# A change to a kernel

A Trainium2 kernel in raw Bass. Each change is traced through the code before it is run; then its result is given, and at the end why.

## The inputs

From the reference program:

~~~python
kernel_name = 'mk_flamingo_gated_d1_seqx_r4_d8b72b'
~~~

The reference program's inputs, by name, type and shape:

~~~text
x: float32 [8, 512, 256]
ctx_1024: float32 [8, 1024, 256]
g_xattn: float32 [1]
g_ffn: float32 [1]
L0_xattn_cos: float32 [1024, 32]
L0_xattn_sin: float32 [1024, 32]
L0_xattn_ln_lat_g: float32 [256]
L0_xattn_ln_lat_b: float32 [256]
L0_xattn_ln_ctx_g: float32 [256]
L0_xattn_ln_ctx_b: float32 [256]
L0_xattn_Wq: float32 [256, 1024]
L0_xattn_Wkv: float32 [256, 2048]
L0_xattn_Wo: float32 [1024, 256]
L0_xattn_bo: float32 [256]
L0_ffn_router_w: float32 [64, 256]
L0_ffn_correction_bias: float32 [64]
L0_ffn_up_w: float32 [64, 256, 128]
L0_ffn_down_w: float32 [64, 128, 256]
L0_ffn_shared_up_w: float32 [256, 512]
L0_ffn_shared_down_w: float32 [512, 256]
~~~

## The kernel

This version passes the check below. Parts that the changes do not touch are left out, as marked.

~~~python
from contextlib import ExitStack
import concourse.bass as bass
from concourse import mybir
ALU = mybir.AluOpType
ACT = mybir.ActivationFunctionType
F32 = mybir.dt.float32
FR = mybir.dt.float32r
P = 128
B, N, S, D = 8, 512, 1024, 256
H, DH = 16, 64
PAIRS = H // 2
NT = N // P
ST = S // P
C2 = D // P
EPS = 1e-5
CH = 2 * N
# ... lines 17 to 19 left out
def f32(ap):
    return ap.bitcast(F32)
class Persistent:
    def __init__(self, nc, ctx):
        def sb(name, shape, dt=F32):
            return ctx.enter_context(nc.sbuf_tensor(name, shape, dt))
        self.ident = sb("ident", [P, P])
        self.x1 = sb("x1", [P, B * NT, D])
# ... lines 28 to 31 left out
        self.gates = sb("gates", [P, 2])
        self.minus_half = sb("minus_half", [P, NT])
        self.ones = sb("ones", [P, 1])
# ... lines 35 to 40 left out
class Norms:
    LAT_STEPS = 6
    def __init__(self, nc, pers, sem, name):
        self.nc, self.pers = nc, pers
        self.bn_done, self.stats_done = sem(name + "bn_done"), sem(name + "stats_done")
        self.rstd_step, self.rstd_done, self.normed = (sem(name + "rstd_step"), sem(name + "rstd_done"),
                                                       sem(name + "normed"))
    def moments_of(self, dve, sources, first, n_done):
        pers = self.pers
        for t, src in enumerate(sources):
# ... lines 51 to 57 left out
    def normalise(self, dve, sources, places, first, n_done):
        pers = self.pers
        dve.wait_ge(self.rstd_done, n_done + 1)
        for t, (src, dst) in enumerate(zip(sources, places)):
            st = dve.tensor_scalar(dst, src, pers.moments[:, first + t, 0:1],
                                   pers.power[:, 2, first + t:first + t + 1], ALU.subtract, ALU.mult)
        st.then_inc(self.normed, 1)
    def reciprocals(self, pool, tiles, latent, n_done, n_step):
        pers = self.pers
        k = 0
        def do(out, in0, in1, op, last=False):
            nonlocal k
            pool.tensor_tensor(out, in0, in1, op).then_inc(self.rstd_done if last else self.rstd_step, 1)
# ... lines 71 to 79 left out
        do(a, var, eps, ALU.add)
        do(rr, a, minus_half, ALU.pow, not latent)
        if latent:
            do(r, rr, rr, ALU.mult)
            do(r, r, var, ALU.mult)
# ... lines 85 to 91 stand in the diff
        def sem(name):
# ... lines 93 to 104 stand in the diff
            return split[:, pair, part, c], raw[:, c, :, pair]
        block = ctx.enter_context(nc.Block())
        @block.sync
        def _(sp):
            for c in range(C2):
                sp.dma_start(raw[:, c, 0], ins["Wq"][c * P:(c + 1) * P, :].rearrange("p (g m) -> p g m", m=P)
# ... lines 111 to 117 stand in the diff
            for pair in range(PAIRS):
# ... lines 119 to 134 stand in the diff
            loads = sem("small_loads")
            act.dma_start(pers.cos[:], ins["cos"].rearrange("(t p) d -> p t d", p=P)).then_inc(loads, 16)
            act.dma_start(pers.sin[:], ins["sin"].rearrange("(t p) d -> p t d", p=P)).then_inc(loads, 16)
            for k, who in enumerate(("lat", "ctx")):
                for c in range(C2):
                    act.dma_start(pers.gain[:, k, c:c + 1], ins[f"ln_{who}_g"][c * P:(c + 1) * P].unsqueeze(1)
                                  ).then_inc(loads, 16)
                    act.dma_start(pers.shift[:, k, c:c + 1], ins[f"ln_{who}_b"][c * P:(c + 1) * P].unsqueeze(1)
                                  ).then_inc(loads, 16)
            act.dma_start(gates_in[:, 0:1], ins["g_xattn"].partition_broadcast(P)).then_inc(loads, 16)
            act.dma_start(gates_in[:, 1:2], ins["g_ffn"].partition_broadcast(P)).then_inc(loads, 16)
            act.wait_ge(wq_loaded, 16 * 4)
# ... lines 147 to 154 stand in the diff
        def _(pool):
            pool.memset(pers.ident[:], 0.0).then_inc(zeroed, 1)
            pool.memset(pers.minus_half[:], -0.5)
            pool.memset(pers.eps[:], EPS)
            pool.memset(pers.ones[:], 1.0).then_inc(zeroed, 1)
# ... lines 160 to 164 left out
            norms.reciprocals(pool, slice(NT, NT + ST), False, 1, norms.LAT_STEPS)
        @block.vector
        def _(dve):
            for pair in range(PAIRS):
                dve.wait_ge(w_hi, C2 * (pair + 1))
# ... lines 170 to 178 stand in the diff
            norms.moments_of(dve, latents, 0, 0)
            dve.wait_ge(rows_loaded, 16)
# ... lines 181 to 187 stand in the diff
        def sem(name):
            return ctx.enter_context(nc.semaphore(name))
        affine = sb("affine", [P, 2, C2, N])
# ... lines 191 to 241 stand in the diff
            return (g - jj) // 2 * 3 + 2 * jj
        def loop(eng, step, boundary=None, per_iteration=None, prepare=None):
            with eng.Fori(0, B) as b:
                if boundary:
                    boundary(b)
                with eng.Fori(0, PAIRS // 2) as i:
                    for jj in range(2):
# ... lines 249 to 251 left out
                        for c in range(8):
                            step(g, jj, c, True, True)
                            if prepare:
                                prepare(b, i, jj, g, c)
            g = B * PAIRS
            if per_iteration:
# ... lines 258 to 311 stand in the diff
                for u in range(3):
                    if u == 2:
                        pe.wait_ge(aff_act, b * 3 + 1)
                        pe.wait_ge(aff_dve, b * 3 + 1)
                    for c in range(C2):
                        for t in range(NT):
                            mm = pe.transpose(scores[:, u % 2, c * N + t * P:c * N + (t + 1) * P],
                                              x_nat[:, u * NT + t, c * P:(c + 1) * P], pers.ident[:])
# ... lines 320 to 359 stand in the diff
                            mm = pe.matmul(ps_kv[:, 0:2 * P], ctx_t[:, a, cc, c * P:(c + 1) * P],
                                           w[:, jj, bb, cc, 1:3].rearrange("p t m -> p (t m)"),
# ... lines 362 to 413 stand in the diff
            act.wait_ge(init, 2)
            def boundary(b):
                for u in range(3):
                    dst = (lat_t[:, 0], ctx_t[:, 0, :, 0:N], ctx_t[:, 0, :, N:S])[u]
                    k = 0 if u == 0 else 1
                    act.wait_ge(turned, 1 + b * 6 + 2 * u + 1)
                    act.wait_ge(t_lo, 1 + b * 6 + (2 if u == 2 else 0))
                    act.activation(affine[:, u % 2, 0], scores[:, u % 2, 0:N], ACT.Identity,
                                   bias=pers.shift[:, k, 0:1], scale=pers.gain[:, k, 0:1]).then_inc(aff_act, 1)
                    for c, done in enumerate((aff_act, aff_dve)):
# ... lines 424 to 481 stand in the diff
                if c == LAT_SLOT + 1 and jj == 0:
                    norms.reciprocals(pool, slice(0, 1), True, units_before(g, jj), n_step)
                if c == CTX_SLOT + 1:
# ... lines 485 to 494 stand in the diff
                    pool.tensor_tensor(k_rot[:, buf, :, 0:DH // 2], rope_c[:, buf, :, 0:DH // 2],
# ... lines 496 to 520 stand in the diff
                    if c == LAT_SLOT:
                        norms.moments_of(dve, latent, 0, units_before(g, jj))
                    if c == LAT_SLOT + 3:
                        norms.normalise(dve, latent, [x_nat[:, bass.ds(i, 1), :].rearrange("p a n -> p (a n)")], 0,
                                  units_before(g, jj))
                tile = [x_nat[:, bass.ds(NT + i * 2 + jj, 1), :].rearrange("p a n -> p (a n)")]
                if c == CTX_SLOT:
                    dve.wait_ge(x_loaded[jj], (g - jj) // 2 * 16 + 16)
# ... lines 529 to 531 left out
            def boundary(b):
                def shifted(u):
                    k = 0 if u == 0 else 1
                    dve.wait_ge(turned, 1 + b * 6 + 2 * u + 2)
                    dve.wait_ge(t_lo, 1 + b * 6 + (2 if u == 2 else 0))
                    dve.tensor_scalar(affine[:, u % 2, 1], scores[:, u % 2, N:2 * N], pers.gain[:, k, 1:2],
                                      pers.shift[:, k, 1:2], ALU.mult, ALU.add).then_inc(aff_dve, 1)
                def low(u):
                    dst = (lat_t, ctx_t[:, :, :, 0:N], ctx_t[:, :, :, N:S])[u]
                    for c in range(C2):
                        dve.wait_ge(t_hi, b * 6 + 2 * u + c + 1)
                        dve.tensor_tensor(dst[:, 1, c], affine[:, u % 2, c], f32(dst[:, 0, c]), ALU.subtract
                                          ).then_inc(t_lo, 1)
                shifted(0)
                shifted(1)
                low(0)
# ... lines 548 to 609 stand in the diff
TG = 2 * N
GT = TG // P
NE = E_R + E_S
ROUTE_SCALE = 2.5
TAKEN = -3.0e38
def ffn(nc, pers, ins, out, gates_dram):
    groups = B * N // TG
    with ExitStack() as ctx:
        def sb(name, shape, dt=F32):
            return ctx.enter_context(nc.sbuf_tensor(name, shape, dt))
        def sem(name):
            return ctx.enter_context(nc.semaphore(name))
# ... lines 622 to 625 left out
        earlier = sb("earlier", [P, GROUPS_R, GROUPS_R])
# ... lines 627 to 640 left out
        total = sb("total", [P, GT])
# ... lines 642 to 656 left out
        ps_h = ctx.enter_context(nc.psum_tensor("ps_h", [P, 2, N], F32))
        ps_c = ctx.enter_context(nc.psum_tensor("ps_c", [P, 2, N], F32))
        ps_acc = ctx.enter_context(nc.psum_tensor("ps_acc", [P, C2, 2, N], F32))
# ... lines 660 to 692 left out
        def _(sp):
            sp.dma_start(bo[:], ins["bo"].partition_broadcast(P)).then_inc(loaded, 16)
            sp.dma_start(bias[:], ins["correction_bias"].partition_broadcast(P)).then_inc(loaded, 16)
            sp.dma_start(router[:], ins["router_w"]).then_inc(loaded, 16)
            def load_up(x, e, par):
                if e is None:
                    src = ins["shared_up_w"][:, x * P:(x + 1) * P]
                else:
                    src = ins["up_w"][bass.ds(e, 1)].rearrange("a c n -> (a c) n")
                sp.dma_start(up_raw[:, par], src.rearrange("(c p) n -> p c n", p=P)).then_inc(up_loaded[par], 16)
            def load_dn(x, e, par):
                if e is None:
                    src = ins["shared_down_w"][x * P:(x + 1) * P, :]
                else:
                    src = ins["down_w"][bass.ds(e, 1)].rearrange("a k n -> (a k) n")
# ... lines 708 to 788 left out
        def _(pe):
            pe.wait_ge(loaded, 48)
            for c in range(C2):
                mm = pe.transpose(ps_c[:, 0, c * E_R:(c + 1) * E_R], router[:, c * P:(c + 1) * P],
                                  pers.ident[0:E_R, 0:E_R])
            mm.then_inc(turned_w, 1)
            def down(g, base, par, static, n, last):
# ... lines 796 to 799 left out
                for m in range(C2):
                    for k, (wp, gp) in enumerate(((0, g_hi), (0, g_lo), (1, g_hi))):
                        mm = pe.matmul(ps_acc[:, m, n], dn_w[:, par, wp, m * P:(m + 1) * P], gp[:, n],
                                       start=(first and k == 0), stop=(last and k == 2))
                mm.then_inc(s_dn, 1)
            def visit(g, x, e, static):
                par = x % 2 if isinstance(x, int) else (-1 - static) % 2
                base = g * NE + x
                for n in range(2):
# ... lines 809 to 813 left out
                    for c in range(C2):
                        for wp, xp in ((0, 0), (0, 1), (1, 0)):
                            mm = pe.matmul(ps_h[:, n], up_w[:, par, wp, c], x_t[:, xp, c, n * N:(n + 1) * N],
# ... lines 817 to 821 left out
            def turn(n):
                pe.wait_ge(x_normed, n + 1)
                for half in range(2):
                    for c in range(C2):
                        for t in range(GT // 2):
                            mm = pe.transpose((ps_h, ps_c)[half][:, c, t * P:(t + 1) * P],
                                              x_nat[:, half * (GT // 2) + t, c * P:(c + 1) * P], pers.ident[:])
                        mm.then_inc(x_turned, 1)
            def logits(n):
                pe.wait_ge(x_copied, n * 4 + 4)
                for t in range(GT):
                    for c in range(C2):
                        mm = pe.matmul(ps_c[:, 0, t * E_R:(t + 1) * E_R], x_f[:, c, t * P:(t + 1) * P],
                                       router_t[:, c], start=(c == 0), stop=(c == C2 - 1))
                mm.then_inc(logits_done, 1)
            def routed(g):
                pe.wait_ge(gates_done, g + 1)
                for t in range(GT // 2):
                    mm = pe.transpose(ps_c[:, 0, t * P:(t + 1) * P],
# ... lines 841 to 845 left out
            with pe.Fori(0, groups) as g:
# ... lines 847 to 852 left out
                for t in range(GT):
# ... lines 854 to 856 left out
                    for c in range(C2):
                        o = ((t % 2) * C2 + c) * P
                        mm = pe.transpose(bank[:, o:o + P], y_t[:, c, t * P:(t + 1) * P], pers.ident[:])
# ... lines 860 to 931 left out
        def _(dve):
# ... lines 933 to 960 left out
            def statistics(n, part):
                x1g = pers.x1[:, bass.ds(n % groups * GT, GT), :]
                half = slice(part % 2 * (GT // 2), (part % 2 + 1) * (GT // 2))
# ... lines 964 to 986 left out
            def lows(n):
                for half in range(2):
                    for c in range(C2):
                        dve.wait_ge(x_high, n * 4 + 2 * half + c + 1)
                        dve.tensor_tensor(x_t[:, 1, c, half * N:(half + 1) * N], x_f[:, c, half * N:(half + 1) * N],
                                          f32(x_t[:, 0, c, half * N:(half + 1) * N]), ALU.subtract).then_inc(x_low, 1)
            for part in range(TAIL):
                statistics(0, part)
            with dve.Fori(0, groups) as g:
# ... lines 996 to 1048 left out
                for t in range(0, GT, 2):
# ... lines 1050 to 1052 left out
                    dve.tensor_tensor(y_out[:, t:t + 2], ps_acc[:, (t % 4) // 2, t // 4].rearrange(
                        "p (t n) -> p t n", t=2), x1g[:, t:t + 2], ALU.add).then_inc(y_added, 1)
INS = {"x": "x", "ctx_1024": "ctx", "g_xattn": "g_xattn", "g_ffn": "g_ffn", "L0_xattn_cos": "cos", "L0_xattn_sin": "sin",
       "L0_xattn_ln_lat_g": "ln_lat_g", "L0_xattn_ln_lat_b": "ln_lat_b", "L0_xattn_ln_ctx_g": "ln_ctx_g",
       "L0_xattn_ln_ctx_b": "ln_ctx_b", "L0_xattn_Wq": "Wq", "L0_xattn_Wkv": "Wkv", "L0_xattn_Wo": "Wo",
       "L0_xattn_bo": "bo", "L0_ffn_router_w": "router_w", "L0_ffn_correction_bias": "correction_bias",
       "L0_ffn_up_w": "up_w", "L0_ffn_down_w": "down_w", "L0_ffn_shared_up_w": "shared_up_w",
# ... lines 1060 to 1071 stand in the diff
    import concourse.bacc as _bacc
    from concourse.bass_utils import run_bass_kernel_spmd as _run
    nc = _bacc.Bacc("TRN2", target_bir_lowering=False, num_devices=1)
    arrays, ins = {}, {}
    for name, short in INS.items():
        a = _np.ascontiguousarray(inputs[name])
        arrays[f"in_{name}"] = a
        ins[short] = nc.dram_tensor(f"in_{name}", a.shape, mybir.dt.from_np(a.dtype), kind="ExternalInput").ap()
# ... lines 1080 to 1083 left out
~~~

## The check

Each version is built for the chip and then run in the instruction-level simulator with its race detector on. The run must end, and the outputs must be finite and agree with the reference within bounds. A version can fail by a data race, a semaphore race, a deadlock, NaN or inf, wrong values, a read of memory that it has not written, or a refusal by the build. The simulator fills memory that was never written with NaN and refuses most reads of bytes that still belong to an earlier tile.

## Change 1, to the kernel above

~~~diff
--- before.py
+++ after.py
@@ -85,7 +85,7 @@
             do(r, r, eps, ALU.add)
             do(r, r, minus_half, ALU.pow)
             do(rr, r, rr, ALU.mult, True)
-def setup(nc, pers, ins, w_dram, wo_dram):
+def setup(nc, pers, ins, w_dram):
     with ExitStack() as ctx:
         def sb(name, shape, dt=F32):
             return ctx.enter_context(nc.sbuf_tensor(name, shape, dt))
@@ -93,12 +93,9 @@
             return ctx.enter_context(nc.semaphore(name))
         raw = sb("w_raw", [P, C2, 3, PAIRS, P])
         split = sb("w_split", [P, PAIRS, 2, C2, 3, P], FR)
-        wo_raw = sb("wo_raw", [DH, H, D])
-        wo_split = sb("wo_split", [DH, H, 2, D], FR)
         gates_in = sb("gates_in", [P, 2])
-        wq_loaded, wo_loaded, x_loaded = sem("wq_loaded"), sem("wo_loaded"), sem("x_loaded_first")
+        wq_loaded, x_loaded = sem("wq_loaded"), sem("x_loaded_first")
         gates_done, w_hi, lo_done, stored = sem("tanh_of_gates"), sem("w_hi"), sem("lo_done"), sem("stored")
-        wo_hi_done, wo_lo_done, wo_stored = sem("wo_hi_done"), sem("wo_lo_done"), sem("wo_stored")
         zeroed, selected = sem("zeroed"), sem("selected")
         norms, rows_loaded = Norms(nc, pers, sem, "first_"), sem("rows_loaded")
         def parts(part, pair, c):
@@ -111,7 +108,6 @@
                              ).then_inc(wq_loaded, 16)
                 sp.dma_start(raw[:, c, 1:3], ins["Wkv"][c * P:(c + 1) * P, :].rearrange(
                     "p (t g m) -> p t g m", t=2, m=P)).then_inc(wq_loaded, 16)
-            sp.dma_start(wo_raw[:], ins["Wo"].rearrange("(h d) n -> d h n", d=DH)).then_inc(wo_loaded, 16)
             sp.dma_start(pers.x1[:, 0:NT, :], ins["x"][0].rearrange("(t p) c -> p t c", p=P)).then_inc(x_loaded, 16)
             sp.dma_start(pers.x_nat[:, NT:NT + ST], ins["ctx"][0].rearrange("(t p) c -> p t c", p=P)
                          ).then_inc(rows_loaded, 16)
@@ -119,16 +115,7 @@
                 sp.wait_ge(lo_done, pair + 1)
                 sp.dma_start(w_dram[pair], f32(split[:, pair]).rearrange("p a c t m -> p (a c t m)")
                              ).then_inc(stored, 16)
-            sp.wait_ge(wo_lo_done, 1)
-            for hh in range(2):
-                last = PAIRS - 1 - hh
-                heads = f32(wo_split[:]).rearrange("d (j h) k n -> d j h k n", h=2)[:, :, hh]
-                sp.dma_start(wo_dram[hh + 1:PAIRS, :, hh].rearrange("j d k n -> d j k n"), heads[:, 0:last]
-                             ).then_inc(wo_stored, 16)
-                sp.dma_start(wo_dram[0:hh + 1, :, hh].rearrange("j d k n -> d j k n"), heads[:, last:PAIRS]
-                             ).then_inc(wo_stored, 16)
             sp.wait_ge(stored, 16 * PAIRS)
-            sp.wait_ge(wo_stored, 16 * 4)
             sp.wait_ge(x_loaded, 16)
         @block.scalar
         def _(act):
@@ -147,8 +134,6 @@
             for pair in range(PAIRS):
                 for c in range(C2):
                     act.activation(*parts(0, pair, c), ACT.Copy).then_inc(w_hi, 1)
-            act.wait_ge(wo_loaded, 16)
-            act.activation(wo_split[:, :, 0], wo_raw[:], ACT.Copy).then_inc(wo_hi_done, 1)
             act.wait_ge(loads, 16 * 12)
             act.activation(pers.gates[:], gates_in[:], ACT.Tanh).then_inc(gates_done, 1)
         @block.gpsimd
@@ -170,9 +155,6 @@
                 for c in range(C2):
                     last = dve.tensor_tensor(*parts(1, pair, c), f32(parts(0, pair, c)[0]), ALU.subtract)
                 last.then_inc(lo_done, 1)
-            dve.wait_ge(wo_hi_done, 1)
-            dve.tensor_tensor(wo_split[:, :, 1], wo_raw[:], f32(wo_split[:, :, 0]), ALU.subtract
-                              ).then_inc(wo_lo_done, 1)
             latents = [pers.x1[:, t] for t in range(NT)]
             places = [pers.x_nat[:, t] for t in range(NT + ST)]
             dve.wait_ge(x_loaded, 16)
@@ -181,7 +163,7 @@
             norms.moments_of(dve, places[NT:], NT, 1)
             norms.normalise(dve, latents, places[:NT], 0, 0)
             norms.normalise(dve, places[NT:], places[NT:], NT, 1)
-def attention(nc, pers, ins, w_dram, wo_dram):
+def attention(nc, pers, ins, w_dram):
     with ExitStack() as ctx:
         def sb(name, shape, dt=F32):
             return ctx.enter_context(nc.sbuf_tensor(name, shape, dt))
@@ -191,51 +173,45 @@
         ctx_t = sb("ctx_t", [P, 2, C2, S], FR)
         lat_t = sb("lat_t", [P, 2, C2, N], FR)
         w = sb("w", [P, 2, 2, C2, 3, P], FR)
+        wo = sb("wo", [P, 2, D])
         q_s = sb("q_s", [P, 2, N], FR)
-        wo = sb("wo", [P, 2, 2, D], FR)
+        q_t = sb("q_t", [P, 2, 2, 2, N], FR)
         k_t = sb("k_t", [P, 2, 2, S], FR)
-        v = sb("v", [P, 2, ST, 2, P], FR)
-        q_t = sb("q_t", [P, 2, 2, 2, N], FR)
+        v = sb("v", [P, 2, ST, P])
         rope_c = sb("rope_c", [P, 2, 2, DH])
         rope_s = sb("rope_s", [P, 2, 2, DH])
         k_rot = sb("k_rot", [P, 2, 2, DH])
         k_nat = sb("k_nat", [P, 2, 2, P], FR)
         e = sb("e", [P, 4, CH])
-        e_hi = sb("e_hi", [P, 4, CH], FR)
-        e_lo = sb("e_lo", [P, 2, CH], FR)
-        e_sum = sb("e_sum", [P, CH])
-        e_fold = sb("e_fold", [P, 2, N])
-        o_hi = sb("o_hi", [P, 2, N], FR)
-        o_lo = sb("o_lo", [P, N], FR)
+        e_sum = sb("e_sum", [P, 2, CH])
+        ones = sb("ones_dh", [P, DH])
+        o_raw = sb("o_raw", [P, N])
+        r_den = sb("r_den", [P, N])
+        o_n = sb("o_n", [P, N])
         x_nat = pers.x_nat
-        r_den = sb("r_den", [P, 2, NT])
-        r_gate = sb("r_gate", [P, 2, NT])
         scores = ctx.enter_context(nc.psum_tensor("scores", [P, 2, CH], F32))
         ps_o = ctx.enter_context(nc.psum_tensor("ps_o", [P, N], F32))
         ps_kv = ctx.enter_context(nc.psum_tensor("ps_kv", [P, N], F32))
         ps_kt = ctx.enter_context(nc.psum_tensor("ps_kt", [P, N], F32))
         ps_y = ctx.enter_context(nc.psum_tensor("ps_y", [P, 2, D], F32))
-        DEN = 256
+        y_flat = ps_y[:].rearrange("p a n -> p (a n)")
         init = sem("init")
         norms = Norms(nc, pers, sem, "next_")
         x1_loaded, x_loaded = sem("x1_loaded"), (sem("x_loaded_even"), sem("x_loaded_odd"))
         turned = sem("turned")
         aff_act, aff_dve, t_hi, t_lo = sem("aff_act"), sem("aff_dve"), sem("t_hi"), sem("t_lo")
-        w_loaded, wo_loaded = (sem("w_loaded_even"), sem("w_loaded_odd")), sem("wo_loaded")
-        s_scores, s_exp, s_clip, s_ehi, s_elo, s_sum = (sem("s_scores"), sem("s_exp"), sem("s_clip"),
-                                                         sem("s_ehi"), sem("s_elo"), sem("s_sum"))
-        s_pv, s_ohi, s_olo = sem("s_pv"), sem("s_ohi"), sem("s_olo")
-        s_kv, s_m0, s_vhi = sem("s_kv"), sem("s_m0"), sem("s_vhi")
-        s_rope, s_rot, s_khi, s_klo, s_kt, s_kte = (sem("s_rope"), sem("s_rot"), sem("s_khi"), sem("s_klo"),
-                                                    sem("s_kt"), sem("s_kte"))
+        w_loaded, wo_loaded = ((sem("w_loaded_even"), sem("w_loaded_odd")),
+                               (sem("wo_loaded_even"), sem("wo_loaded_odd")))
         q_loaded = sem("q_loaded")
-        s_q, s_qhi, s_den, s_y, s_m2 = sem("s_q"), sem("s_qhi"), sem("s_den"), sem("s_y"), sem("s_m2")
-        s_rden, s_gate = sem("s_rden"), sem("s_gate")
-        DEN_HEAD = {2: 1, 6: 0}
-        QUERIES = 0
-        OUT = {2: (1, 0), 4: (1, 1), 6: (0, 0), 7: (0, 1)}
-        USES = sorted(OUT)
-        SUM_FREE = [1, 1, 2, 3]
+        s_scores, s_exp, s_clip, s_sum, s_pv = (sem("s_scores"), sem("s_exp"), sem("s_clip"), sem("s_sum"),
+                                                sem("s_pv"))
+        s_kv, s_v, s_rope, s_rot, s_khi, s_klo, s_kt, s_kte = (
+            sem("s_kv"), sem("s_v"), sem("s_rope"), sem("s_rot"), sem("s_khi"), sem("s_klo"), sem("s_kt"),
+            sem("s_kte"))
+        s_q, s_qhi, s_qlo = sem("s_q"), sem("s_qhi"), sem("s_qlo")
+        s_den, s_rec, s_oraw, s_on, s_out, s_add = sem("s_den"), sem("s_rec"), sem("s_oraw"), sem("s_on"), sem("s_out"), sem("s_add")
+        SUM_READ = [1, 2, 3, 4, 5, 5, 6, 7]
+        OUT = {4: 0, 6: 1}
         LAT_SLOT, CTX_SLOT = 0, 4
         UNITS = NT + ST
         def units_before(g, jj):
@@ -258,54 +234,51 @@
                 per_iteration(None, g, 0, 0)
             for c in range(8):
                 step(g, 0, c, False, True)
-            for c in range(7):
+            for c in range(8):
                 step(g + 1, 1, c, False, False)
         block = ctx.enter_context(nc.Block())
         @block.sync
         def _(sp):
             sp.dma_start(f32(w[:, 0]).rearrange("p a c t m -> p (a c t m)"), w_dram[0]).then_inc(w_loaded[0], 16)
+            sp.dma_start(wo[:, 0], ins["Wo"][0:P, :]).then_inc(wo_loaded[0], 16)
             for b in range(1, B):
                 sp.dma_start(pers.x1[:, b * NT:(b + 1) * NT, :],
                              ins["x"][b].rearrange("(t p) c -> p t c", p=P)).then_inc(x1_loaded, 16)
-            def load_wo(j):
-                src = wo_dram[j] if isinstance(j, int) else wo_dram[bass.ds(j, 1)].rearrange("a d h k n -> (a d) h k n")
-                for half in range(2):
-                    sp.dma_start(f32(wo[half * DH:(half + 1) * DH]), src).then_inc(wo_loaded, 16)
             def per_iteration(b, g, j, jj):
-                if not (isinstance(g, int)):
+                if b is not None:
                     sp.wait_ge(s_kv, 1 + g * 8)
                     sp.dma_start(f32(w[:, 1 - jj]).rearrange("p a c t m -> p (a c t m)"),
                                  w_dram[bass.ds((j + 1) % PAIRS, 1)].rearrange("a p n -> (a p) n")
                                  ).then_inc(w_loaded[1 - jj], 16)
-                sp.wait_ge(s_y, 1 + g * 4)
-                load_wo(j)
+                sp.wait_ge(s_out, 2 + 2 * g)
+                if b is not None:
+                    src = ins["Wo"][bass.ds((j + PAIRS - 1) % PAIRS * P, P), :]
+                else:
+                    src = ins["Wo"][(PAIRS - 1) * P:PAIRS * P, :]
+                sp.dma_start(wo[:, 1 - jj], src).then_inc(wo_loaded[1 - jj], 16)
                 if b is not None:
                     sp.wait_ge(turned, 1 + b * 6 + 6)
                     sp.dma_start(x_nat[:, bass.ds(NT + j, 1), :].rearrange("p a c -> p (a c)"),
                                  ins["ctx"][bass.ds((b + 1) % B, 1), bass.ds(j * P, P), :].rearrange("a p c -> (a p) c")
                                  ).then_inc(x_loaded[jj], 16)
-                    sp.wait_ge(s_m2, g * 5 + 3)
+                    sp.wait_ge(s_qlo, g + 1)
                     for head in range(2):
                         for half in range(2):
                             sp.dma_start(f32(q_t[half * DH:(half + 1) * DH, jj, head]),
                                          f32(q_s[head * DH:(head + 1) * DH])).then_inc(q_loaded, 16)
             loop(sp, lambda *a: None, per_iteration=per_iteration)
-            g = B * PAIRS + 1
-            sp.wait_ge(s_y, 1 + 4 * g)
-            load_wo(1)
             sp.wait_ge(w_loaded[0], 16 * (B * PAIRS // 2 + 1))
             sp.wait_ge(w_loaded[1], 16 * (B * PAIRS // 2))
-            sp.wait_ge(wo_loaded, 32 * (B * PAIRS + 2))
+            sp.wait_ge(wo_loaded[0], 16 * (B * PAIRS // 2 + 1))
+            sp.wait_ge(wo_loaded[1], 16 * (B * PAIRS // 2 + 1))
             sp.wait_ge(q_loaded, 1 + 64 * B * PAIRS)
             sp.wait_ge(x_loaded[0], 16 * (B * PAIRS // 2))
             sp.wait_ge(x_loaded[1], 16 * (B * PAIRS // 2))
         @block.tensor
         def _(pe):
             pe.wait_ge(init, 2)
-            pe.matmul(ps_kv[:], v[:, 1, 0, 0, :], q_t[:, 1, 0, 0, :], start=True, stop=True)
-            pe.matmul(ps_o[:], v[:, 1, 0, 0, :], q_t[:, 1, 0, 0, :], start=True, stop=False)
-            pe.matmul(ps_y[:].rearrange("p a n -> p (a n)"), v[:, 1, 0, 0, :], q_t[:, 1, 0, 0, :], start=True, stop=True
-                      ).then_inc(s_y, 1)
+            pe.matmul(ps_kv[:], k_t[:, 1, 0, 0:P], q_t[:, 1, 0, 0, :], start=True, stop=True)
+            pe.matmul(ps_o[:], k_t[:, 1, 0, 0:P], q_t[:, 1, 0, 0, :], start=True, stop=False)
             def boundary(b):
                 pe.wait_ge(norms.normed, 1 + b * UNITS)
                 pe.wait_ge(s_exp, 2 + b * (8 * PAIRS))
@@ -320,40 +293,26 @@
                         mm.then_inc(turned, 1)
             def step(g, jj, c, project, attend):
                 att = 1 - jj
-                q4 = c % 4
-                if c == 0 and project and jj == 0:
-                    pe.wait_ge(aff_act, g // PAIRS * 3 + 3)
-                    pe.wait_ge(aff_dve, g // PAIRS * 3 + 3)
                 if attend:
+                    if c == 0 and project and jj == 0:
+                        pe.wait_ge(aff_act, g // PAIRS * 3 + 3)
+                        pe.wait_ge(aff_dve, g // PAIRS * 3 + 3)
                     pe.wait_ge(s_exp, 1 + g * 8 + c)
                     if c == 0:
                         pe.wait_ge(q_loaded, 1 + g * 64)
                         pe.wait_ge(s_kte, 1 + g * 8)
-                    if c == 3:
+                    if c == 6:
                         pe.wait_ge(s_kte, 1 + g * 8 + 2)
-                    for r in range(2):
-                        s = 2 * q4 + r
+                    for hh in range(2):
                         for part in range(2):
-                            mm = pe.matmul(scores[:, c % 2, r * N:(r + 1) * N],
-                                           k_t[:, att, c // 4, s * P:(s + 1) * P],
-                                           q_t[:, att, c // 4, part, :], start=(part == 0), stop=(part == 1))
+                            mm = pe.matmul(scores[:, c % 2, hh * N:(hh + 1) * N], k_t[:, att, hh, c * P:(c + 1) * P],
+                                           q_t[:, att, hh, part, :], start=(part == 0), stop=(part == 1))
                     mm.then_inc(s_scores, 1)
-                turn = project or (attend and c < 2)
-                if c in DEN_HEAD and (attend or c == 2):
-                    hh = DEN_HEAD[c]
-                    pe.wait_ge(s_kte, 1 + (g * 8 + c if project else B * PAIRS * 8 + 2))
-                    if not project:
-                        pe.wait_ge(s_rden, g * 2 + (0 if c == 2 else 1))
-                    pe.wait_ge(s_sum, g * 8 + (4 if c == 2 else 8))
-                    for t in range(NT):
-                        mm = pe.matmul(ps_kt[:, DEN + t:DEN + t + 1], e_fold[:, hh, t * P:(t + 1) * P],
-                                       pers.ones[:], start=True, stop=True)
-                    mm.then_inc(s_den, 1)
-                if c == 0 and project:
-                    pe.wait_ge(t_lo, 1 + g // PAIRS * 6 + 6)
-                    pe.wait_ge(w_loaded[jj], (g - jj) // 2 * 16 + 16)
                 if project:
-                    pe.wait_ge(s_m0, 1 + g * 8 + c + 1)
+                    if c == 0:
+                        pe.wait_ge(t_lo, 1 + g // PAIRS * 6 + 6)
+                        pe.wait_ge(w_loaded[jj], (g - jj) // 2 * 16 + 16)
+                    pe.wait_ge(s_rope, g * 8 + c + 1)
                     k = 0
                     for cc in range(C2):
                         for a, bb in ((0, 0), (0, 1), (1, 0)):
@@ -362,52 +321,52 @@
                                            start=(k == 0), stop=(k == 5))
                             k += 1
                     mm.then_inc(s_kv, 1)
-                if project and c == QUERIES:
-                    pe.wait_ge(s_m2, g * 5 + 2)
-                    k = 0
-                    for cc in range(C2):
-                        for a, bb in ((0, 0), (0, 1), (1, 0)):
-                            mm = pe.matmul(ps_y[:].rearrange("p a n -> p (a n)"), w[:, jj, bb, cc, 0],
-                                           lat_t[:, a, cc, :], start=(k == 0), stop=(k == 5))
-                            k += 1
-                    mm.then_inc(s_q, 1)
-                if turn:
+                    if c == 0:
+                        pe.wait_ge(s_add, 2 + g * 2)
+                        k = 0
+                        for cc in range(C2):
+                            for a, bb in ((0, 0), (0, 1), (1, 0)):
+                                mm = pe.matmul(y_flat, w[:, jj, bb, cc, 0], lat_t[:, a, cc, :],
+                                               start=(k == 0), stop=(k == 5))
+                                k += 1
+                        mm.then_inc(s_q, 1)
+                if project or (attend and c < 2):
                     pe.wait_ge(s_kte, 1 + g * 8 + c)
-                    if c in DEN_HEAD:
-                        pe.wait_ge(s_rden, g * 2 + (1 if c == 2 else 2))
                     pe.wait_ge(s_klo, g * 8 + c + 1)
                     for hh in range(2):
                         mm = pe.transpose(ps_kt[:, hh * P:(hh + 1) * P], f32(k_nat[:, c % 2, hh]), pers.ident[:])
                     mm.then_inc(s_kt, 1)
-                def project_out(hh, half, use):
-                    pe.wait_ge(s_m2, use)
-                    pe.wait_ge(s_olo, g * 2 + (1 if hh else 2))
-                    pe.wait_ge(wo_loaded, g * 32 + 32)
+                if attend or c < 2:
+                    tile = (c + 6) % 8
+                    buf = att if c >= 2 else 1 - att
+                    pe.wait_ge(s_clip, 1 + g * 8 + c)
+                    if c == 2:
+                        pe.wait_ge(s_oraw, g + 1)
+                    for hh in range(2):
+                        mm = pe.matmul(ps_o[hh * DH:(hh + 1) * DH, :], v[:, buf, tile, hh * DH:(hh + 1) * DH],
+                                       e[:, tile % 4, hh * N:(hh + 1) * N], start=(tile == 0), stop=(tile == 7))
+                    mm.then_inc(s_pv, 1)
+                if c == 1:
+                    if project:
+                        pe.wait_ge(s_qlo, g + 1)
+                    else:
+                        pe.wait_ge(s_add, 2 + g * 2)
+                    pe.wait_ge(s_sum, g * 7 + 4)
+                    for hh in range(2):
+                        mm = pe.matmul(y_flat[hh * DH:(hh + 1) * DH], ones[:], e_sum[:, 1 - jj, hh * N:(hh + 1) * N],
+                                       start=True, stop=True)
+                    mm.then_inc(s_den, 1)
+                if c in OUT:
+                    half = OUT[c]
+                    if half == 0:
+                        pe.wait_ge(s_on, g + 1)
+                        pe.wait_ge(wo_loaded[jj], (g - jj) // 2 * 16 + 16)
+                    else:
+                        pe.wait_ge(s_add, 2 + g * 2 + 1)
                     for i in range(2):
                         t = 2 * half + i
-                        for k, (o_part, wpart) in enumerate(((o_hi[:, hh], 0), (o_hi[:, hh], 1), (o_lo[:], 0))):
-                            mm = pe.matmul(ps_y[:, i, :], o_part[:, t * P:(t + 1) * P], wo[:, hh, wpart, :],
-                                           start=(k == 0), stop=(k == 2))
-                    mm.then_inc(s_y, 1)
-                if attend or c < 2:
-                    x4 = (c + 2) % 4
-                    hh = ((c + 6) % 8) // 4
-                    buf = att if c >= 2 else 1 - att
-                    pe.wait_ge(s_elo, 1 + g * 8 + c)
-                    if c in (2, 6):
-                        pe.wait_ge(s_olo, g * 2 + (1 if c == 2 else 2))
-                    for r in range(2):
-                        s = 2 * x4 + r
-                        for part, e_part in enumerate((e_hi, e_lo)):
-                            place = x4 % (4 if part == 0 else 2)
-                            mm = pe.matmul(ps_o[:], v[:, buf, s, hh, :], e_part[:, place, r * N:(r + 1) * N],
-                                           start=(x4 == 0 and r == 0 and part == 0),
-                                           stop=(x4 == 3 and r == 1 and part == 1))
-                    mm.then_inc(s_pv, 1)
-                if c in OUT and (attend or OUT[c][0] == 1):
-                    hh, half = OUT[c]
-                    before_it = g * 5 + 2 if project else B * PAIRS * 5 + 1 + (0 if attend else 4)
-                    project_out(hh, half, 1 + before_it + USES.index(c))
+                        mm = pe.matmul(ps_y[:, i, :], o_n[:, t * P:(t + 1) * P], wo[:, jj], start=True, stop=True)
+                    mm.then_inc(s_out, 1)
             loop(pe, step, boundary)
         @block.scalar
         def _(act):
@@ -424,58 +383,55 @@
                         act.wait_ge(done, b * 3 + u + 1)
                         act.activation(dst[:, c], affine[:, u % 2, c], ACT.Copy).then_inc(t_hi, 1)
             def step(g, jj, c, project, attend):
-                if c in DEN_HEAD and (attend or c == 2):
-                    hh = DEN_HEAD[c]
-                    act.wait_ge(s_pv, 1 + g * 8 + c + 2)
-                    act.activation(o_hi[:, hh], ps_o[:], ACT.Copy).then_inc(s_ohi, 1)
-                if attend or c == 0:
-                    act.wait_ge(s_clip, 1 + g * 8 + c)
-                    act.wait_ge(s_pv, 1 + g * 8 + c)
-                    act.activation(e_hi[:, (c + 3) % 4], e[:, (c + 3) % 4], ACT.Copy).then_inc(s_ehi, 1)
+                if c == 2:
+                    act.wait_ge(s_pv, 2 + g * 8 + 2)
+                    act.wait_ge(s_on, g)
+                    act.activation(o_raw[:], ps_o[:], ACT.Copy).then_inc(s_oraw, 1)
                 if attend:
                     act.wait_ge(s_scores, g * 8 + c + 1)
-                    act.wait_ge(s_sum, g * 8 + 4 * (c // 4) + SUM_FREE[c % 4])
+                    act.wait_ge(s_pv, 1 + g * 8 + c)
+                    act.wait_ge(s_sum, g * 7 + SUM_READ[c])
                     act.activation(e[:, c % 4], scores[:, c % 2], ACT.Exp, scale=SCALE).then_inc(s_exp, 1)
-                if project and c == QUERIES + 1:
-                    act.wait_ge(s_q, g + 1)
-                    act.activation(q_s[:, 0], ps_y[:].rearrange("p a n -> p (a n)"), ACT.Copy
-                                   ).then_inc(s_qhi, 1)
                 if project or (attend and c == 0):
                     act.wait_ge(s_rot, g * 8 + c + 1)
                     act.activation(k_nat[:, (c + 1) % 2, :, 0:DH], k_rot[:, (c + 1) % 2], ACT.Copy
                                    ).then_inc(s_khi, 1)
                 if project:
                     act.wait_ge(s_kv, 1 + g * 8 + c + 1)
-                    act.activation(v[:, jj, c, :, 0:DH], ps_kv[:, P:2 * P].rearrange("p (h d) -> p h d", h=2),
-                                   ACT.Copy).then_inc(s_vhi, 1)
+                    act.activation(v[:, jj, c], ps_kv[:, P:2 * P], ACT.Copy).then_inc(s_v, 1)
                 if project or (attend and c < 2):
                     buf = jj if c >= 2 else 1 - jj
                     s = (c + 6) % 8
                     act.wait_ge(s_kt, g * 8 + c + 1)
                     act.activation(k_t[:, buf, :, s * P:(s + 1) * P],
                                    ps_kt[:, 0:2 * P].rearrange("p (h n) -> p h n", h=2), ACT.Copy).then_inc(s_kte, 1)
+                if project and c == 0:
+                    act.wait_ge(s_q, g + 1)
+                    act.activation(q_s[:, 0], y_flat, ACT.Copy).then_inc(s_qhi, 1)
             loop(act, step, boundary)
         @block.gpsimd
         def _(pool):
-            pool.sem_inc(s_pv, 2 + 1)
-            pool.sem_inc(s_sum, 2)
-            pool.sem_inc(s_exp, 1 + 1)
-            pool.sem_inc(s_m2, 1)
-            pool.sem_inc(q_loaded, 1)
-            for counted in (s_clip, s_elo, t_lo, turned, norms.normed, s_khi, s_kte, s_m0, s_kv, s_vhi):
+            pool.sem_inc(s_exp, 2)
+            pool.sem_inc(s_clip, 2)
+            pool.sem_inc(s_pv, 2)
+            pool.sem_inc(s_sum, 3)
+            pool.sem_inc(s_add, 2)
+            pool.sem_inc(s_out, 2)
+            pool.sem_inc(s_on, 1)
+            for counted in (q_loaded, t_lo, turned, norms.normed, s_khi, s_kte, s_kv, s_v, s_den):
                 pool.sem_inc(counted, 1)
             def fill(t, value):
                 n = len(t.shape) - 1
                 names = " ".join("abcd"[:n])
                 return pool.memset(t if n == 1 else t.rearrange(f"p {names} -> p ({names})"), value)
-            for t in (k_nat[:, 0], k_nat[:, 1], v[:, 1]):
+            for t in (k_nat[:, 0], k_nat[:, 1]):
                 fill(f32(t), 0.0)
             fill(k_rot[:], 0.0)
-            fill(r_gate[:], 1.0)
             fill(f32(q_t[:, 1]), 0.0)
-            fill(f32(e_hi[:, 2]), 0.0)
-            fill(f32(e_lo[:, 0]), 0.0)
-            fill(e_sum[:], 1.0).then_inc(init, 1)
+            fill(e[:, 2], 0.0)
+            fill(e[:, 3], 0.0)
+            fill(ones[:], 1.0)
+            fill(e_sum[:, 1], 1.0).then_inc(init, 1)
             pool.wait_ge(init, 2)
             def prepare(b, i, jj, g, c):
                 n_step = (g - jj) // 2 * (norms.LAT_STEPS + 2) + jj * (norms.LAT_STEPS + 1)
@@ -485,10 +441,6 @@
                     norms.reciprocals(pool, slice(NT, NT + 1), False, units_before(g, jj) + (1 - jj),
                                       n_step + (1 - jj) * norms.LAT_STEPS)
             def step(g, jj, c, project, attend):
-                if project or (attend and c < 2):
-                    pool.wait_ge(s_khi, 1 + g * 8 + c)
-                    pool.tensor_tensor(k_nat[:, c % 2, :, DH:P], k_rot[:, c % 2], f32(k_nat[:, c % 2, :, 0:DH]),
-                                       ALU.subtract).then_inc(s_klo, 1)
                 if project or (attend and c == 0):
                     buf = (c + 1) % 2
                     pool.wait_ge(s_rope, g * 8 + c + 1)
@@ -496,25 +448,23 @@
                                        rope_s[:, buf, :, DH // 2:DH], ALU.subtract)
                     pool.tensor_tensor(k_rot[:, buf, :, DH // 2:DH], rope_c[:, buf, :, DH // 2:DH],
                                        rope_s[:, buf, :, 0:DH // 2], ALU.add).then_inc(s_rot, 1)
-                q = (c + 3) % 4
-                if q and (attend or c == 0):
-                    head = g * 8 + (0 if c == 0 else 4 if c < 5 else 8)
-                    pool.wait_ge(s_clip, 1 + g * 8 + c)
-                    pool.wait_ge(s_sum, head + q - 1)
-                    pool.tensor_tensor(e_sum[:], e[:, 0] if q == 1 else e_sum[:], e[:, q], ALU.add).then_inc(s_sum, 1)
-                    if q == 3:
-                        pool.wait_ge(s_sum, head + 3)
-                        pool.tensor_tensor(e_fold[:, 0 if c == 4 else 1], e_sum[:, 0:N], e_sum[:, N:2 * N], ALU.add
-                                           ).then_inc(s_sum, 1)
+                if c != 1 and (attend or c == 0):
+                    tile = (c + 7) % 8
+                    total = e_sum[:, 1 - jj if c == 0 else jj]
+                    pool.wait_ge(s_clip, 2 + g * 8 + c)
+                    if c == 2:
+                        pool.wait_ge(s_den, g + 1)
+                    else:
+                        pool.wait_ge(s_sum, g * 7 + (3 if c == 0 else c + 2))
+                    pool.tensor_tensor(total, e[:, 0] if c == 2 else total, e[:, tile % 4], ALU.add).then_inc(s_sum, 1)
             loop(pool, step, prepare=prepare)
         @block.vector
         def _(dve):
             half_cols = DH // 2
             dve.memset(f32(k_t[:, 1]).rearrange("p h n -> p (h n)"), 0.0)
-            dve.memset(f32(v[:, 0, ST // 2:ST]).rearrange("p t h n -> p (t h n)"), 0.0)
-            dve.memset(e[:, 3], 1.0).then_inc(init, 1)
+            dve.memset(v[:, 0, ST - 2:ST].rearrange("p t m -> p (t m)"), 0.0)
+            dve.memset(v[:, 1].rearrange("p t m -> p (t m)"), 0.0).then_inc(init, 1)
             dve.wait_ge(init, 2)
-            dve.wait_ge(x1_loaded, 16 * (B - 1))
             def prepare(b, i, jj, g, c):
                 if jj == 0:
                     latent = [pers.x1[:, bass.ds((b + 1) % B * NT + i, 1), :].rearrange("p a n -> p (a n)")]
@@ -548,62 +498,43 @@
                 shifted(2)
                 low(1)
                 low(2)
+                dve.wait_ge(x1_loaded, 16 * (B - 1))
             def step(g, jj, c, project, attend):
-                def add_out(hh, half, n_y):
-                    dve.wait_ge(s_y, n_y)
-                    for i in range(2):
-                        t = 2 * half + i
-                        row = x1_row(g - 1 if c == 0 else g, hh, t)
-                        last = dve.scalar_tensor_tensor(out=row, in0=ps_y[:, i, :], scalar=r_gate[:, hh, t:t + 1],
-                                                        in1=row, op0=ALU.mult, op1=ALU.add)
-                    last.then_inc(s_m2, 1)
                 if project or (attend and c == 0):
                     buf = (c + 1) % 2
                     tile = (c + 7) % 8
-                    vbuf = jj if c else 1 - jj
-                    dve.wait_ge(s_vhi, 1 + g * 8 + c)
+                    dve.wait_ge(s_v, 1 + g * 8 + c)
                     keys = ps_kv[:, 0:P].rearrange("p (a d) -> p a d", d=half_cols)
                     for table, dst in ((pers.cos, rope_c), (pers.sin, rope_s)):
                         last = dve.tensor_tensor(dst[:, buf].rearrange("p h (k d) -> p (h k) d", k=2), keys,
                                                  table[:, tile].unsqueeze(1).broadcast_to([P, 4, half_cols]), ALU.mult)
                     last.then_inc(s_rope, 1)
-                    dve.tensor_tensor(v[:, vbuf, tile, :, DH:P], ps_kv[:, P:2 * P].rearrange("p (h d) -> p h d", h=2),
-                                      f32(v[:, vbuf, tile, :, 0:DH]), ALU.subtract).then_inc(s_m0, 1)
-                if c == 0:
-                    add_out(0, 1, g * 4 + 1)
-                if c - 1 in OUT and (attend or OUT[c - 1][0] == 1):
-                    hh, half = OUT[c - 1]
-                    dve.wait_ge(s_gate, g * 2 + (1 if hh else 2))
-                    add_out(hh, half, 1 + g * 4 + USES.index(c - 1) + 1)
-                if c in DEN_HEAD and (attend or c == 2):
-                    hh = DEN_HEAD[c]
-                    dve.wait_ge(s_ohi, g * 2 + (1 if c == 2 else 2))
-                    dve.tensor_tensor(o_lo[:], ps_o[:], f32(o_hi[:, hh]), ALU.subtract).then_inc(s_olo, 1)
-                if c in DEN_HEAD and (attend or c == 2):
-                    hh = DEN_HEAD[c]
-                    n = g * 2 + (1 if c == 2 else 2)
-                    dve.wait_ge(s_den, n)
-                    dve.reciprocal(r_den[:, hh], ps_kt[:, DEN:DEN + NT]).then_inc(s_rden, 1)
-                    dve.wait_ge(s_rden, n)
-                    dve.tensor_scalar(r_gate[:, hh], r_den[:, hh], pers.gates[:, 0:1], None, ALU.mult
-                                      ).then_inc(s_gate, 1)
-                if attend or c == 0:
-                    x4 = (c + 3) % 4
-                    dve.wait_ge(s_ehi, g * 8 + c + 1)
-                    dve.wait_ge(s_pv, 3 + g * 8 + c)
-                    dve.tensor_tensor(e_lo[:, x4 % 2], e[:, x4], f32(e_hi[:, x4]), ALU.subtract).then_inc(s_elo, 1)
+                if project or (attend and c < 2):
+                    dve.wait_ge(s_khi, 1 + g * 8 + c)
+                    dve.tensor_tensor(k_nat[:, c % 2, :, DH:P], k_rot[:, c % 2], f32(k_nat[:, c % 2, :, 0:DH]),
+                                      ALU.subtract).then_inc(s_klo, 1)
+                if project and c == 1:
+                    dve.wait_ge(s_qhi, g + 1)
+                    dve.tensor_tensor(q_s[:, 1], y_flat, f32(q_s[:, 0]), ALU.subtract).then_inc(s_qlo, 1)
+                if c in (2, 3):
+                    half = slice((c - 2) * D, (c - 1) * D)
+                    dve.wait_ge(s_den, 1 + g + 1)
+                    dve.reciprocal(r_den[:, half], y_flat[:, half]).then_inc(s_rec, 1)
+                if c == 3:
+                    dve.wait_ge(s_rec, g * 2 + 2)
+                    dve.wait_ge(s_oraw, g + 1)
+                    dve.tensor_tensor(o_n[:], o_raw[:], r_den[:], ALU.mult).then_inc(s_on, 1)
+                if c - 1 in OUT:
+                    half = OUT[c - 1]
+                    dve.wait_ge(s_out, 2 + g * 2 + half + 1)
+                    batch = ((g + 6) // PAIRS + B - 1) % B
+                    rows = (pers.x1[:, batch * NT + 2 * half:batch * NT + 2 * half + 2, :] if isinstance(g, int) else
+                            pers.x1[:, bass.ds(batch * NT + 2 * half, 2), :]).rearrange("p a n -> p (a n)")
+                    dve.scalar_tensor_tensor(out=rows, in0=y_flat, scalar=pers.gates[:, 0:1], in1=rows,
+                                             op0=ALU.mult, op1=ALU.add).then_inc(s_add, 1)
                 if attend:
-                    dve.wait_ge(s_exp, 1 + g * 8 + c + 2)
+                    dve.wait_ge(s_exp, 2 + g * 8 + c + 1)
                     dve.tensor_scalar(e[:, c % 4], e[:, c % 4], EXP_HI, EXP_LO, ALU.min, ALU.max).then_inc(s_clip, 1)
-                if project and c == QUERIES + 1:
-                    dve.wait_ge(s_qhi, g + 1)
-                    dve.tensor_tensor(q_s[:, 1], ps_y[:].rearrange("p a n -> p (a n)"), f32(q_s[:, 0]), ALU.subtract
-                                      ).then_inc(s_m2, 1)
-            def x1_row(g, hh, t):
-                batch = ((g + (7 if hh == 0 else 6)) // PAIRS + B - 1) % B
-                if isinstance(batch, int):
-                    return pers.x1[:, batch * NT + t, :]
-                return pers.x1[:, bass.ds(batch * NT + t, 1), :].rearrange("p a n -> p (a n)")
             loop(dve, step, boundary, prepare=prepare)
 E_R, E_S = 64, 4
 GROUPS_R, PER_G, TOP_G, TOP_K = 8, 8, 4, 8
@@ -1060,12 +991,11 @@
        "L0_ffn_shared_down_w": "shared_down_w"}
 def program(nc, ins, out):
     w_dram = nc.dram_tensor("w_pairs", [PAIRS, P, 2 * C2 * 3 * P], F32, kind="Internal").ap()
-    wo_dram = nc.dram_tensor("wo_heads", [PAIRS, DH, 2, 2, D], F32, kind="Internal").ap()
     gates_dram = nc.dram_tensor("gates_by_expert", [E_R, TG], F32, kind="Internal").ap()
     with ExitStack() as ctx:
         pers = Persistent(nc, ctx)
-        setup(nc, pers, ins, w_dram, wo_dram)
-        attention(nc, pers, ins, w_dram, wo_dram)
+        setup(nc, pers, ins, w_dram)
+        attention(nc, pers, ins, w_dram)
         ffn(nc, pers, ins, out, gates_dram)
 def kernel(**inputs):
     import numpy as _np
~~~

### Trace

1. The diff, in its order.
 - Setup: `wo_raw`, `wo_split`, `wo_dram`, their DMAs and all `wo_*` waits go.
 - Attention buffers: `wo`, `v`, `e`, `e_sum` are F32. `ones`, `o_raw`, `r_den`, `o_n` are new. `e_hi`, `e_lo`, `e_fold`, `o_hi`, `o_lo`, `r_gate` go.
 - Semaphores: `s_rec`, `s_oraw`, `s_on`, `s_out`, `s_add`, `s_qlo`, `s_v` are new, and the preset increments change.
 - Loop tail: unit 65 runs 8 steps.
 - SP: `wo` comes straight from `Wo`, double-buffered.
 - PE: scores per head, `ps_o` in two 64-partition halves, denominators and outputs in `ps_y`.
 - ACT: `o_raw` copy, whole-width `v` copy.
 - Pool: seven adds per unit. DVE: `k_nat` low part, reciprocals, `o_n`, one add per half.

2. Setup. The removed waits (`wo_stored`, `wo_loaded`, `wo_hi_done`, `wo_lo_done`) go with their increments, and `wo_dram` has no reader left. Closed.

3. Let n = 8g + c. Does the `e` ring hold? Exp n gives `s_exp` = n+3, and the clip waits `2 + g * 8 + c + 1`. Clip n gives `s_clip` = n+3. PV at step n uses tile n-2 and waits n+1; the Pool uses tile n-1 and waits n+2. Both match. Exp n reuses the slot of n-4, whose PV at step n-2 gives `s_pv` = n+1, the value ACT waits for.

4. Sums: `s_sum` starts at 3. The c=0 add gives 7g+4, and c from 2 to 7 gives 7g+c+3. `SUM_READ` needs tile 4 (7g+1), 5 (7g+2), 6 (7g+3), 7 (7g+4), 0 and 1 (7g+5), 2 (7g+6), 3 (7g+7): exactly the list. `e_sum[:, jj]` is restarted at c=2 after `s_den` >= g+1; the denominator matmul of unit g-1 gives g+1. Unit 65 waits 459 = 7*65+4, which the c=0 add supplies.

5. Does the first trip read unwritten bytes? `e[:, 2]`, `e[:, 3]`, `e_sum[:, 1]`, `ones` and `q_t[:, 1]` are filled by the Pool; `k_t[:, 1]`, `v[:, 1]` and `v[:, 0, 6:8]` by DVE; both come before `init` 2. `ps_o` is started by the dummy matmul over all 128 partitions, so steps 0 and 1 add zeros. `ps_y` has no dummy now, but its first reader is the query copy after `s_q`. Each denominator is at least 128. No NaN appears.

6. Keys. DVE rope n waits `s_v` >= n+1, given by the copy of n-1; PE projects n after `s_rope` >= n+1, so both readers of `ps_kv` are done and ordered with each other. The low part now on DVE reads `k_rot` of n-1; the Pool overwrites that buffer only after rope n+1, which follows it on DVE's queue. ACT rewrites `k_nat` after waiting for the transpose of it (`s_kt`). Closed.

7. `wo`. Unit g outputs pair g-2. The load in unit g-1 fetches `(j + PAIRS - 1) % PAIRS` with j = g-1, hence g-2. It waits `s_out` >= 2+2(g-1), given by the outputs of unit g-2, which used that slot. Each parity receives 33 loads, matching the final waits. Batch for unit 65: (71//8+7)%8 = 7, correct. Unit 0 adds zeros to batch 7 after `x1_loaded`.

8. `ps_y` up to the denominators. Queries wait `s_add` >= 2+2g, so the previous unit's adds are done. PE then waits `s_qlo` >= g+1 in projecting units, and `s_add` >= 2+2g in units 64 and 65, before overwriting the bank. DVE's reciprocals wait `s_den` >= g+2, and the preset of 1 plus g+1 matmul groups gives that. Correct.

9. `s_on`. The Pool runs `pool.sem_inc(s_on, 1)`. DVE increments once per unit at c=3, so `o_n` of unit g brings the value to g+2. PE at c=4 runs `pe.wait_ge(s_on, g + 1)`. That value is already reached by the multiply of unit g-1, or by the preset when g=0. Is the order kept by something else?

10. Middle unit, g=10, c=4: earlier in the same PE step, `pe.wait_ge(s_rope, g * 8 + c + 1)` asks for 85, the rope of step 4. It stands on DVE's queue after both reciprocals and `o_n` of c=3. The Trainium skill gives VectorE a strict FIFO, so in projecting units the `s_rope` wait hides the short count.

11. Unit 64, `project` False, c=4. PE waits `s_exp` >= 517, which is the exp of c=2, and `s_clip` >= 517, which is the clip of c=2 (512+2+3). Neither reaches DVE's c=3. `s_on` >= 65 was met by unit 63, and `wo_loaded[0]` concerns DMAs only. So `pe.matmul(ps_y[:, i, :], o_n[...], wo[:, jj], ...)` can write `ps_y` while DVE's c=3 reciprocal reads its second half, and can read `o_n` while DVE writes it.

12. Unit 65, `attend` False: steps 2 and 3 issue nothing on PE. After the c=1 denominators, the c=4 matmuls need `s_on` >= 66, met by unit 64, and `wo_loaded[1]` >= 528, whose load waits only for `s_out` >= 130 from unit 63. PE therefore overwrites the denominators at once, while DVE's reciprocals of c=2 and c=3 have only `s_den` behind them. The Trainium skill warns that a TensorE write and a VectorE read on one bank and quadrant at the same time is a collision, beyond the wrong data. No wait orders the pair.

13. The ACT side: `act.wait_ge(s_on, g)` before `o_raw` is likewise a unit late. There the order survives: in unit 65 ACT waits `s_pv` 524, that PV waited `s_clip` 522, and that clip is the last of unit 64, after its `o_n`. In earlier units `s_rot` of step 0 follows the rope on DVE. Closed.

14. Deadlock or refusal? PE c=1 needs the query low part and the c=0 sum, neither of which depends on PE's later steps. The short `s_on` waits can only pass early. The 64-partition outputs start at 0 and 64, and the new matmuls use F32 on both sides. Nothing found.

15. Weighing: the steady loop is ordered, though by `s_rope` rather than by `s_on`. The unprojected units 64 and 65 lose that cover, so `ps_y` and `o_n` are accessed with no order between PE and DVE. In unit 65 no wait orders PE behind DVE's reciprocals, so a detector should report the conflict before wrong values are compared. The forecast is a data race.

Verdict before the run: it fails with a data race (chance of passing: 6 in 100).

### Result

The version failed with a data race.

~~~text
PsumBankConflict: PSUM bank conflict (core 0): PE WRITE(ps_y) and the earlier DVE READ(ps_y) both use PSUM bank 7, partitions 0-31, and nothing orders them: the earlier instruction is DVE instruction #2954 and engine PE is only synchronized with DVE instructions through #2953.
Prior Instruction I-2037 : DVE Reciprocal wait:S[s_den]>=66 out=[dt.float32@r_den_set+256:[[512, 128], [1, 256]]] in=[dt.float32@ps_y_set+256:[[512, 128], [1, 256]]]  update:S[s_rec]++1
Current Instruction I-948 :  PE Matmult wait:S[wo_loaded_even]>=528 out=[dt.float32@ps_y_set:[[512, 128], [1, 256]]] in=[dt.float32@wo_set:[[512, 128], [1, 256]], dt.float32@o_n_set:[[512, 128], [1, 128]]] start_tensor_calc=True stop_tensor_calc=True tile_size=(128, 128) tile_position=(0, 0) 
~~~

## Trying a fix

Step 11 found this fault. `s_den` >= 66 with offset 256 is unit 64's c=3 reciprocal; `wo_loaded_even` >= 528 at offset 0 is its c=4 output matmul on PE. The `s_on` thresholds omit the preset; step 13's ACT wait has the same slip.

~~~diff
--- before.py
+++ after.py
@@ -360,5 +360,5 @@
                     half = OUT[c]
                     if half == 0:
-                        pe.wait_ge(s_on, g + 1)
+                        pe.wait_ge(s_on, g + 2)
                         pe.wait_ge(wo_loaded[jj], (g - jj) // 2 * 16 + 16)
                     else:
@@ -386,5 +386,5 @@
                 if c == 2:
                     act.wait_ge(s_pv, 2 + g * 8 + 2)
-                    act.wait_ge(s_on, g)
+                    act.wait_ge(s_on, g + 1)
                     act.activation(o_raw[:], ps_o[:], ACT.Copy).then_inc(s_oraw, 1)
                 if attend:
~~~

PE's first output matmul now waits for the multiply of its own unit, behind both reciprocals on DVE; ACT waits for the previous unit's. Final counts suffice: unit 65 asks 67 on PE and 66 on ACT, and its multiply raises `s_on` to 67. That multiply needs only PE's c=1 and ACT's c=2, so no cycle appears. The remaining risk is a fault in unit 65, in numerical error, or in left-out code, since the run stopped in unit 64. Chance of passing: 85 in 100.

The patched version passed the check.

The pass confirms the longer PE wait for the pair in the message; it was not run on a chip. The patch cures the fault. No run tested the ACT hunk alone; by step 13 it adds only unneeded order. "needs only PE's c=1 and ACT's c=2" is false in projecting units: DVE's c=3 first waits `dve.wait_ge(s_v, 1 + g * 8 + c)`, hence PE's c=2 projection. It is false in unit 64 too: DVE's clip of c=2 stands ahead of c=3 and waits for the exp of PE's c=2 scores. No cycle follows.

## Why change 1 failed

The deciding rule, from the message and the Trainium skill's PSUM page, is that PE writes and DVE reads of one bank and quadrant must be ordered, even on different columns. Before the change, `project_out` waited `s_m2` and `s_olo`, both raised by DVE. On a chip an overlap raises `PSUM_COLLISION` and corrupts reads, and a stale `o_n` could be multiplied. Not run on a chip.

The trace in hindsight. The forecast was right. Step 9 found the short count, step 10 the cover in projecting units, and step 11 the pair, unit and reciprocal half that the message prints.

Step 1 is false in calling `r_den` new: the diff only changes its shape, from `[P, 2, NT]` to `[P, N]`. Step 5 claims more than the printed code supports in "Each denominator is at least 128". Unit 0 gives 128, and unit 1 gives 1024 if the clip leaves 1.0 as it is, but from unit 2 on the sums depend on real scores and on `EXP_LO`, which is not printed.

Step 12's race in unit 65 recounts correctly (`s_on` 66, `wo_loaded[1]` 528), but the run stopped on unit 64 first. In the patched version PE waits there for 67, and the race is gone. The pass agrees with steps 3, 4 and 14 on ring counts, sums and deadlock.

To carry over. When a semaphore gets a preset increment, recount every wait against preset plus trips. Then test the loop's tail units, where skipped work removes other waits that hid a value one too low.
